# A change to a kernel

A Trainium2 kernel in raw Bass. Each change is traced through the code before it is run; then its result is given, and at the end why.

## The inputs

From the reference program:

~~~python
kernel_name = 'mk_gnn_preln_d1_gnn_r8_e1dc40'
_drawn_inputs = setup_inputs
def setup_inputs(seed: int=0):
    np.random.seed(seed)
    _w = jnp.asarray
    def _rec_inputs():
        import jax
        import jax.numpy as jnp
        _gk = jax.random.key(seed)
        x = -0.000202 + 1 * jax.random.normal(jax.random.fold_in(_gk, 1), (12500, 128), jnp.float32)
        src = jax.random.randint(jax.random.fold_in(_gk, 2), (200000,), 0, 12500, jnp.int32)
        dst = jax.random.randint(jax.random.fold_in(_gk, 3), (200000,), 0, 12500, jnp.int32)
        _o = jnp.argsort(dst, stable=True)
        src = src[_o]
        dst = dst[_o]
        edge_attr_128 = -8.16379e-05 + 0.999858 * jax.random.normal(jax.random.fold_in(_gk, 12), (200000, 128), jnp.float32)
        edge_weight = jax.random.uniform(jax.random.fold_in(_gk, 13), (200000,), jnp.float32, 0.0, 0.999998)
        return (x, src, dst, edge_attr_128, edge_weight)
    x, src, dst, edge_attr_128, edge_weight = _rec_inputs()
    def _L0_gnn_setup():
        import jax, jax.numpy as jnp
        import numpy as np
        N_NODES = 6250
        N_EDGES = 100000
        D = 128
        EPS = 1e-12
        key = jax.random.key(seed)
        ks = jax.random.split(key, 12)
        s = 1.0 / np.sqrt(D)
        return {'node_features': jax.random.normal(ks[0], (N_NODES, D), jnp.float32), 'edge_features': jax.random.normal(ks[1], (N_EDGES, D), jnp.float32), 'src': jax.random.randint(ks[2], (N_EDGES,), 0, N_NODES, jnp.int32), 'dst': jax.random.randint(ks[3], (N_EDGES,), 0, N_NODES, jnp.int32), 'edge_weight_raw': jax.random.uniform(ks[4], (N_EDGES,), jnp.float32), 'W_pool': jax.random.normal(ks[5], (D, D), jnp.float32) * s, 'b_pool': jnp.zeros((D,), jnp.float32), 'W1_self': jax.random.normal(ks[6], (D, D), jnp.float32) * s, 'W1_neigh': jax.random.normal(ks[7], (D, D), jnp.float32) * s, 'b1': jnp.zeros((D,), jnp.float32), 'W2_self': jax.random.normal(ks[8], (D, D), jnp.float32) * s, 'W2_neigh': jax.random.normal(ks[9], (D, D), jnp.float32) * s, 'b2': jnp.zeros((D,), jnp.float32)}
    _L0_gnn_all = _L0_gnn_setup()
    _L0_gnn_in = {k: v for k, v in _L0_gnn_all.items() if k in ('W_pool', 'b_pool', 'W1_self', 'W1_neigh', 'b1', 'W2_self', 'W2_neigh', 'b2')}
    del _L0_gnn_all
    return {'x': x, 'src': src, 'dst': dst, 'edge_attr_128': edge_attr_128, 'edge_weight': edge_weight, 'L0_gnn_W_pool': _L0_gnn_in['W_pool'], 'L0_gnn_b_pool': _L0_gnn_in['b_pool'], 'L0_gnn_W1_self': _L0_gnn_in['W1_self'], 'L0_gnn_W1_neigh': _L0_gnn_in['W1_neigh'], 'L0_gnn_b1': _L0_gnn_in['b1'], 'L0_gnn_W2_self': _L0_gnn_in['W2_self'], 'L0_gnn_W2_neigh': _L0_gnn_in['W2_neigh'], 'L0_gnn_b2': _L0_gnn_in['b2']}
def setup_inputs(seed=0):
    import zlib
    import numpy as np
    out = dict(_drawn_inputs(seed))
    spreads = {'L0_gnn_b_pool': (0.0, 0.8), 'L0_gnn_b1': (0.0, 0.8), 'L0_gnn_b2': (0.0, 0.1)}
    factors = {'edge_weight': 8.0, 'L0_gnn_W_pool': 8.0, 'L0_gnn_W1_neigh': 8.0, 'L0_gnn_W2_neigh': 8.0}
    for name, (base, spread) in spreads.items():
        noise = np.random.default_rng([zlib.crc32(name.encode()), seed]).standard_normal(out[name].shape)
        drawn = base * np.exp(spread * noise) if base else spread * noise
        out[name] = jnp.asarray(drawn.astype(out[name].dtype))
    for name, factor in factors.items():
        out[name] = (out[name] * factor).astype(out[name].dtype)
    return out
~~~

## The kernel

This version passes the check below. Parts that the changes do not touch are left out, as marked.

~~~python
from contextlib import ExitStack
import concourse.bass as bass
from concourse import mybir
P = 128
D = 128
N = 12500
E = 200000
NT = 98
NP = NT * P
TS = 1563
EP = TS * P
T = 16
NB = (TS + T - 1) // T
GT = 4
NGR = (NT + GT - 1) // GT
NG = 16
NX = 16
NS = 3
RW = D + 1
NRS = 3
K = 88
LOADS = [1, 1, 2, 4, 5, 6, 6]
NGX = NGR + K // GT
# ... lines 24 to 33 stand in the diff
NHOT = 4
def quad_steps(u):
    phase, t, n = QUADS[u]
    t = (t + n + 25) // 4 * 4
    while t % 16 == 8 or phase == 0 and any(t + i in XAT for i in range(4)):
        t += 4
    return range(t, t + 4)
def quad_mul(u):
    return QUADS[u][0] * TS + quad_steps(u)[-1] + 1
PICKS = {(phase, t + j * n // NJ): [] for phase, t, n in QUADS for j in range(NJ)}
for u, (phase, t, n) in enumerate(QUADS):
    for j in range(NJ):
        PICKS[phase, t + j * n // NJ].append((u, j))
SOURCES = {(phase, t // T - 3): u for u, (phase, t, n) in enumerate(QUADS)}
# ... lines 48 to 85 stand in the diff
    return XAT[t] if t in XAT else K + AT[t]
NEG = -1.0e38
TINY = 1e-12
ALU = mybir.AluOpType
ACT = mybir.ActivationFunctionType
F32 = mybir.dt.float32
BF16 = mybir.dt.bfloat16
I32 = mybir.dt.int32
TWO = 0x40000000
U8 = mybir.dt.uint8
def tiles_of(g):
    if g >= NGR:
        return range(NGR * GT + (g - NGR) * GT, NGR * GT + (g - NGR + 1) * GT)
    return range(g * GT, min(g * GT + GT, NT))
# ... lines 100 to 109 stand in the diff
assert max(OWN) + AHEAD < TS and OWN_FIRST > len(SPLIT) + AHEAD
def own_groups(b):
    return [g for g in range(3 * b, 3 * b + 3) if 0 <= g < NGR]
def own_load_block(g):
# ... lines 114 to 120 stand in the diff
    scan2 = nc.dram_tensor("scan2", (EP, D), F32).ap()
    own1tab = nc.dram_tensor("own1_tab", (NP, D), F32).ap()
    owntab = nc.dram_tensor("own_tab", (NP, D), F32).ap()
    codes = nc.dram_tensor("codes", (QN, 8 * P), BF16).ap()
    with ExitStack() as ctx:
        def sb(name, shape, dt=F32):
            return ctx.enter_context(nc.sbuf_tensor(name, shape, dt))
        def ps(name, shape, dt=F32):
            return ctx.enter_context(nc.psum_tensor(name, shape, dt))
        def sem(name):
            return ctx.enter_context(nc.semaphore(name))
# ... lines 132 to 140 stand in the diff
        TMP = S[:, NS - 1, :, :].rearrange("p t d -> p (t d)")[:, 0:TS]
        SRC = sb("SRC", [P, TS], I32)
        nh, nl = T * NT, T * P
        CP = sb("CP", [P, nh + nl])
        CUR = CP[:, 0:TS].bitcast(I32)
        PRV = CP[:, nh:nh + TS].bitcast(I32)
        HI = CP[:, 0:nh].bitcast(BF16).rearrange("p (k n t) -> p k n t", k=4, t=8)
        LO = CP[:, nh:nh + nl].bitcast(BF16).rearrange("p (k n t) -> p k n t", k=4, t=8)
        EW = sb("EW", [P, TS])
        M = sb("M", [P, TS])
        C = sb("C", [P, TS])
        WS = sb("WS", [P, TS])
        HL = sb("HL", [P, TS + 1])
        HB = HL[:, :].bitcast(BF16)[:, 0:TS]
        LB = HL[:, :].bitcast(BF16)[:, TS + 1:2 * TS + 1]
# ... lines 156 to 162 left out
        at = [0]
        def part(*shape):
# ... lines 165 to 167 left out
            at[0] += n
            assert at[0] <= K * D
            v = U[:, at[0] - n:at[0]]
# ... lines 171 to 175 left out
        LU = (K * D - at[0]) // (GT * P // 2) * GT
        LOU = U[:, at[0]:at[0] + LU * P // 2].bitcast(BF16).rearrange("p (n d) -> p n d", d=D)
# ... lines 178 to 192 left out
        qi = sb("qi", [P, 1], I32)
# ... lines 194 to 196 left out
        q = sb("q", [P, 1], I32)
        ac = sb("ac", [P, 1])
        eqf = sb("eqf", [P, 1])
        dg = S[:, NS - 1, :, :].rearrange("p t d -> p (t d)")[:, TS:TS + 2 * P].rearrange("p (k n) -> p k n", k=2)
# ... lines 201 to 205 left out
        iot = scr[:, :].bitcast(I32)
# ... lines 207 to 217 left out
        eidx = sb("eidx", [P, NT], I32)
# ... lines 219 to 225 left out
        ki = rn[:, :].bitcast(I32)
# ... lines 227 to 229 left out
        pR = [ps(f"pR{i}", [P, 512]) for i in range(2)]
# ... lines 231 to 243 left out
        s_st = sem("s_st")
        s_norm = sem("s_norm")
        s_tp = sem("s_tp")
        s_h0 = sem("s_h0")
        s_pm = sem("s_pm")
        s_feat = sem("s_feat")
        s_fst = [sem(f"s_fst{i}") for i in range(3)]
        s_v = sem("s_v")
        s_dg = sem("s_dg")
        s_bc = sem("s_bc")
# ... lines 254 to 263 stand in the diff
        s_ws = sem("s_ws")
        s_hl = sem("s_hl")
        s_m = sem("s_m")
        s_c = sem("s_c")
        s_sst = [sem(f"s_sst{i}") for i in range(NS)]
        s_oh = sem("s_oh")
        s_hist = sem("s_hist")
        s_hc = sem("s_hc")
        s_cum = sem("s_cum")
        s_e = sem("s_e")
# ... lines 274 to 291 left out
        s_hst = [sem(f"s_hst{i}") for i in range(3)]
        s_qt = sem("s_qt")
        s_qh = sem("s_qh")
        s_qp = sem("s_qp")
        s_qc = sem("s_qc")
        s_x2 = [sem(f"s_xx{i}") for i in range(3)]
        s_y = sem("s_y")
        s_si = [sem(f"s_si{i}") for i in range(2)]
        s_o2 = sem("s_o2")
        s_od = sem("s_od")
        s_ac = sem("s_ac")
        s_pq = sem("s_pq")
        s_qi = sem("s_qi")
# ... lines 305 to 311 stand in the diff
        def rows(tab, g):
            n = len(tiles_of(g))
            return tab[g * GT * P:(g * GT + n) * P, :].rearrange("(j p) d -> p j d", p=P)
        def uses(slot, n, of):
            return len(range(slot, of, n))
        def all_done(eng, sems, of, times=1):
            for i, s in enumerate(sems):
                eng.wait_ge(s, 16 * uses(i, len(sems), of) * times)
        def arrived(eng, sems, i, of=0, times=1):
            n = len(sems)
            eng.wait_ge(sems[i % n], 16 * (times * uses(i % n, n, of) + i // n + 1))
        iota2 = pC[:, :].bitcast(BF16).rearrange("p (n t) -> p n t", t=8)
        def bank(g):
            return g % 2 if g < NGR else 0
        def low_tile(phase, j):
            if phase == 0:
                return LO1[:, j, :]
            return LOU[:, j, :] if j < LU else LOH[:, j - LU, :]
        def third(phase, g, k):
            r = tiles_of(g)
            a, c = r[0], r[-1] + 1
            if k < 2:
                return AB[:, a:c, k, :]
# ... lines 335 to 340 stand in the diff
            second = (pR[0], pC)[QUADS[u][0]]
            return (pM[0][:, :, :].rearrange("p a b -> p (a b)"), second[:, :])[u % 2]
        def sources(phase):
            return (pR[1], pH)[phase][:, :]
        def raw(g):
            if g >= NGR:
                return XR[:, (g - NGR) * GT:(g - NGR + 1) * GT, :]
            return A[:, g * GT:g * GT + len(tiles_of(g)), :]
        def in_quad(bank, n):
            return bank[:, 0:n * P].rearrange("p (k n) -> p k n", k=n)
        def turned(g):
            return F[:, g % 3, :, :] if g >= NGR else raw(g)
        def projected(g):
            return raw(g) if g >= NGR else F[:, g % 3, 0:len(tiles_of(g)), :]
        def raw_arrived(eng, g):
            if g >= NGR:
                for i in range((g - NGR) * GT, (g - NGR + 1) * GT):
# ... lines 358 to 371 stand in the diff
            def load_x(g):
                sp.dma_start(X[:, g % 3, 0:len(tiles_of(g)), :], rows(x, g)).then_inc(s_x2[g % 3], 16)
            sp.dma_start(SRC[:, 0:K], src[:, 0:K]).then_inc(s_srcx, 16)
            g = 0
            for i, n in enumerate(LOADS):
                a, c = g * GT, min((g + n) * GT, NT)
                sp.dma_start(A[:, a:c, :], x[a * P:c * P, :].rearrange("(j p) d -> p j d", p=P)).then_inc(s_x[i], 16)
                g += n
                if i == 1:
                    sp.dma_start(W[:, 0, :], w_pool).then_inc(s_w, 16)
                    sp.dma_start(BB[:, :], b_pool.rearrange("(a d) -> a d", a=1).to_broadcast([P, D])).then_inc(s_bb, 16)
                if i == 3:
                    sp.dma_start(SRC[:, K:TS], src[:, K:TS]).then_inc(s_src, 16)
# ... lines 385 to 391 stand in the diff
            for i, w in enumerate((w1s, w1n, w2s, w2n)):
                sp.dma_start(W[:, i + 1, :], w).then_inc(s_b, 16)
            for g in range(NGR):
                sp.wait_ge(s_feat, g + 1)
# ... lines 396 to 418 stand in the diff
                    if (phase, b) in SOURCES:
                        load_sources(SOURCES[phase, b])
                    if phase == 0:
                        for g in own_groups(b - 3):
                            load_feat(g)
                        for g in own_groups(b - 1):
                            store_own1(g)
                    if phase:
                        for g in range(NGR):
                            if b == own_load_block(g):
# ... lines 429 to 438 stand in the diff
                    sp.dma_start(tab[:, r[0]:r[-1] + 1, :], SR[phase][:, b % NS, 0:len(r), 0:w])\
                        .then_inc(s_sst[b % NS], 16)
            def load_nodes(g):
                if g >= 3:
                    sp.wait_ge(s_qt, g - 2)
                sp.dma_start(RST[:, g % 3, 0:len(tiles_of(g)), :], rows(htab, g)).then_inc(s_ring[g % 3], 16)
            def store_own(g):
                sp.wait_ge(s_qc, g + 1)
                sp.dma_start(rows(owntab, g), F[:, g % 3, 0:len(tiles_of(g)), :]).then_inc(s_os[g % 3], 16)
            def load_own(g):
                sp.dma_start(RST[:, g % 3, 0:len(tiles_of(g)), :], rows(owntab, g)).then_inc(s_ring[g % 3], 16)
            def load_sources(u):
                phase = QUADS[u][0]
                if phase == 0:
                    sp.wait_ge(s_mul, max(t for t, i in XAT.items() if i * D < NT * P // 2 + 8 * P) + 1)
                else:
                    sp.wait_ge(s_hist, NB)
# ... lines 456 to 464 left out
            def load_feat(g):
# ... lines 466 to 468 left out
                sp.dma_start(raw(g), rows(feat, g)).then_inc(s_ring[g % 3], 16)
            def load_own1(g):
                if g >= 3:
                    sp.wait_ge(s_rst, g - 2)
                sp.dma_start(X[:, g % 3, 0:len(tiles_of(g)), :], rows(own1tab, g)).then_inc(s_ring[g % 3], 16)
# ... lines 474 to 477 left out
            for g in range(NGR):
                sp.wait_ge(s_hn, g + 1)
                sp.dma_start(rows(htab, g), A[:, g * GT:g * GT + len(tiles_of(g)), :])\
                    .then_inc(s_hst[g % 3], 16)
# ... lines 482 to 484 left out
            all_done(sp, s_os, NGR, 2)
# ... lines 486 to 489 left out
            for g in range(NGR):
                sp.wait_ge(s_y, g + 1)
                sp.dma_start(rows(out, g), F[:, g % 3, 0:len(tiles_of(g)), :]).then_inc(s_ost[g % 3], 16)
# ... lines 493 to 495 left out
            all_done(sp, s_ost, NGR)
        @block.gpsimd
        def _(pool):
# ... lines 499 to 503 left out
            pool.iota(qi[:, :], pattern=[[0, 1]], base=-1, channel_multiplier=TS).then_inc(s_cst, 1)
# ... lines 505 to 509 left out
            def gather(dst, table, idx, s):
                pool.indirect_dma_start(out=dst, out_offset=None, in_=table,
                                        in_offset=bass.IndirectOffsetOnAxis(ap=idx, axis=0)).then_inc(s, 16)
            def edge_phase(phase):
                table = (feat, htab)[phase]
                for t in [t for ph, t in GORD if ph == phase]:
                    n = slot_of(phase, t)
                    if n >= NG:
                        ph, before = GORD[n - NG]
                        pool.wait_ge(s_mul, ph * TS + before + 1)
                    c = column(t)
                    gather(G[:, n % NG, :], table, SRC[:, c:c + 1], s_g[n % NG])
            def fix_runs(phase):
                tab = (scan1, scan2)[phase]
                w = (RW, D)[phase]
                all_done(pool, s_sst, NB, phase + 1)
                if phase == 0:
                    pool.wait_ge(s_q, 1)
                gather(FR[:, 0:w], tab, q[:, 0:1], s_fg)
                pool.wait_ge(s_ff, phase + 1)
                pool.indirect_dma_start(out=tab, out_offset=bass.IndirectOffsetOnAxis(ap=q[:, 0:1], axis=0),
                                        in_=FR[:, 0:w], in_offset=None).then_inc(s_fs, 16)
                pool.wait_ge(s_fs, 16 * (phase + 1))
            def node_rows(phase):
                tab = (scan1, scan2)[phase]
# ... lines 535 to 537 left out
                for j in range(NT):
# ... lines 539 to 543 left out
                    gather(NR[:, g % NRS, j % GT, 0:w], tab, eidx[:, j:j + 1], s_n[j % (NRS * GT)])
            pool.wait_ge(s_srcx, 16)
            for t, i in XAT.items():
# ... lines 547 to 550 left out
            all_done(pool, s_fst, NGR)
# ... lines 552 to 554 left out
            all_done(pool, s_hst, NGR)
# ... lines 556 to 559 left out
        def _(act):
            def deviation(g):
                r = tiles_of(g)
# ... lines 563 to 565 left out
            def normalise(g):
                act.wait_ge(s_st, g + 1)
                for j in tiles_of(g):
# ... lines 569 to 573 left out
                act.activation(projected(g), projected(g), ACT.Relu).then_inc(s_feat, 1)
            act.wait_ge(s_v, 1)
            for i in range(NGR + 3):
                if i < NGR:
                    deviation(i)
                if 0 <= i - 1 < NGR:
                    normalise(i - 1)
                if 0 <= i - 3 < NGR:
                    rectify(i - 3)
# ... lines 583 to 616 stand in the diff
                else:
                    arrived(act, s_g, n)
                    v = G[:, n % NG, :]
                if t % 4 == 0 and (phase or t >= 8):
                    act.wait_ge(s_cmb, phase * TS + max(t - 4, 0))
                act.activation(scaled(t), v, ACT.Copy, scale=EW[:, t:t + 1]).then_inc(s_mul, 1)
                if (phase, t) in TAKEN:
                    u = TAKEN[phase, t]
# ... lines 625 to 638 stand in the diff
                    arrived(act, s_sst, b - NS)
                act.activation(S[:, b % NS, 0:len(r), D], WS[:, r[0]:r[-1] + 1], ACT.Copy).then_inc(s_wc, 1)
                if b == 1:
                    act.activation(HB[:, :], PRV, ACT.Copy)
                    act.activation(LB[:, :], CUR, ACT.Copy).then_inc(s_hl, 1)
                if 0 <= b - 1 < NGX - NGR:
                    deviation(NGR + b - 1)
                if 0 <= b - 2 < NGX - NGR:
                    normalise(NGR + b - 2)
                if 0 <= b - 5 < NGX - NGR:
                    rectify(NGR + b - 5)
            for g in range(NGR):
                r = tiles_of(g)
# ... lines 652 to 656 left out
                act.wait_ge(s_ssq, g + 1)
                act.activation(nr[:, r[0]:r[-1] + 1], ss[:, r[0]:r[-1] + 1], ACT.Sqrt).then_inc(s_nsq, 1)
                act.wait_ge(s_rn, g + 1)
                for j in r:
                    ins = act.activation(A[:, j, :], RST[:, g % 3, j % GT, :], ACT.Relu,
                                         scale=rn[:, j:j + 1])
                ins.then_inc(s_hn, 1)
            act.wait_ge(s_nt, NGR)
            all_done(act, s_hst, NGR)
# ... lines 666 to 671 stand in the diff
                            n = len(tiles_of(g))
                            act.wait_ge(s_qt, g + 1)
                            act.activation(NTT[:, g % 2, 0:n, :], in_quad(pR[0], n), ACT.Copy).then_inc(s_qh, 1)
        @block.vector
        def _(dve):
            chain = [0]
            def link(ins):
                chain[0] += 1
                ins.then_inc(s_v, 1)
# ... lines 681 to 683 left out
            def stats(g):
                raw_arrived(dve, g)
                for j in tiles_of(g):
                    ins = dve.bn_stats(st6[:, g % 2, j % GT, :], raw(g)[:, j % GT, :])
                link(ins)
                for j in tiles_of(g):
                    ins = dve.bn_aggr(mv[:, j, :], st6[:, g % 2, j % GT, :])
                ins.then_inc(s_var, 1)
            def scales(g):
                r = tiles_of(g)
# ... lines 694 to 698 left out
            def turn(g):
                dve.wait_ge(s_tp, g + 1)
                if g == NGR:
                    all_done(dve, s_fst, NGR)
                if g >= NGR + 3:
                    dve.wait_ge(s_pm, g - 2)
                dve.tensor_copy(turned(g), pT[bank(g)][:, 0:len(tiles_of(g)), :]).then_inc(s_h0, 1)
            def add_bias(g):
# ... lines 707 to 709 left out
                n = len(tiles_of(g))
# ... lines 711 to 713 left out
            for i in range(NGR + 3):
                if i < NGR:
                    stats(i)
                if 0 <= i - 1 < NGR:
                    scales(i - 1)
                if 0 <= i - 2 < NGR:
                    turn(i - 2)
                if 0 <= i - 3 < NGR:
                    add_bias(i - 3)
# ... lines 723 to 730 stand in the diff
                    link(dve.tensor_scalar(ints[:, 0:4 * P], ints[:, 4 * P:8 * P], P, None, ALU.add))
                    link(dve.tensor_scalar(ints, ints, 16, TWO, ALU.logical_shift_left, ALU.bitwise_or))
                    dve.tensor_copy(QB[0:QN, :], QX[0:QN, :]).then_inc(s_qe, 1)
            dve.wait_ge(s_ew, 16)
            dve.wait_ge(s_cst, 8)
            dve.wait_ge(s_c, 1)
            dve.wait_ge(s_qs, 16)
            def prelude():
                dve.tensor_copy(TMP[:, :], CUR[:, :])
                link(dve.tensor_copy(qb[:, :], qi[:, :]))
                dve.tensor_tensor(eqf[:, :], TMP[:, 0:1], TMP[:, TS - 1:TS], ALU.is_equal)
# ... lines 742 to 750 left out
                dve.tensor_scalar(kcode[:, :].bitcast(I32), ki[:, :].rearrange("p (j k) -> p j k", k=2)[:, :, 1],
                                  16, TWO, ALU.logical_shift_left, ALU.bitwise_or)
                dve.tensor_scalar(dg[:, 0, :], ident[:, :], ac[:, 0:1], None, ALU.mult)
                dve.tensor_scalar(dg[:, 1, :], ident[:, :], TMP[:, TS - 1:TS], None, ALU.mult).then_inc(s_dg, 1)
# ... lines 755 to 766 left out
            def combine(phase, t):
                b, i = t // T, t % T
                g = scaled(t)
                o = SR[phase][:, b % NS, i, 0:D]
                if i == 0 and b >= NS:
                    arrived(dve, s_sst, b - NS, phase * NB)
                elif i == 0 and phase:
                    dve.wait_ge(s_sst[b], 16 * uses(b, NS, NB))
                if t % 4 == 0:
                    dve.wait_ge(s_mul, phase * TS + min(t + 4, TS))
# ... lines 777 to 779 left out
                dve.wait_ge(s_cmb, phase * TS + t)
                prev = SR[phase][:, (t - 1) // T % NS, (t - 1) % T, 0:D]
# ... lines 782 to 802 left out
            def run_ends():
                dve.wait_ge(s_hist, NB)
# ... lines 805 to 827 left out
                dve.tensor_tensor(FR[:, 0:D], FR[:, 0:D], scr[:, :],
                                  (ALU.add, ALU.max)[phase == 0]).then_inc(s_ff, 1)
            def pick(u, j):
                phase, k = QUADS[u][0], u * NJ + j
                if j == 0:
                    arrived(dve, s_si, u)
                    dve.wait_ge(s_o2, k)
                    link(dve.tensor_copy(sources(phase), SE[phase][:, u % 2, :]))
                if k >= NHOT:
# ... lines 837 to 848 stand in the diff
                dve.tensor_tensor(raw(g), in_quad(pR[g % 2], n), BO[0][:, :].unsqueeze(1).to_broadcast([P, n, D]),
                                  ALU.add).then_inc(s_rc, 1)
            def keep_own(g):
                dve.wait_ge(s_qp, g + 1)
                if g >= 3:
                    arrived(dve, s_os, g - 3, NGR)
                n = len(tiles_of(g))
                dve.tensor_tensor(F[:, g % 3, 0:n, :], in_quad(pR[1], n),
                                  BO[1][:, :].unsqueeze(1).to_broadcast([P, n, D]), ALU.add).then_inc(s_qc, 1)
            def beside(b, i):
                if i == T - 1 and b == 0:
                    prelude()
                if i == 0 and b == H0:
                    dve.wait_ge(s_hl, 1)
                for k in hist_of(b):
                    if i == (3, 11)[k % 2]:
                        one_hots(k)
                if (b, i) == (HE + 1, 12):
                    run_ends()
                if (b, i) == (HE + 2, 6):
                    run_indices()
# ... lines 870 to 877 stand in the diff
                    stats(NGR + b - 1)
                if i == 7 and 0 <= b - 3 < NGX - NGR:
                    turn(NGR + b - 3)
                if i == 14 and 0 <= b - 4 < NGX - NGR:
                    add_bias(NGR + b - 4)
            for b in range(NB):
                for t in steps_of(b):
                    combine(0, t)
                    for u, j in PICKS.get((0, t), ()):
                        pick(u, j)
                    beside(b, t % T)
            carry(0)
            dve.wait_ge(s_od, K1)
            def node_scales(g):
                r = tiles_of(g)
# ... lines 893 to 899 left out
            def copy_rows(phase, g):
                n = len(tiles_of(g))
# ... lines 902 to 905 left out
            def add_scaled(phase, g, to):
                dve.wait_ge(s_mm, phase * NGR + g + 1)
                arrived(dve, s_ring, g, NGR, (1, 3)[phase])
                for j in tiles_of(g):
                    ins = dve.scalar_tensor_tensor(out=to[:, j % GT, :], in0=pM[g % 2][:, j % GT, :],
# ... lines 911 to 913 left out
            for i in range(NGR + 1):
# ... lines 915 to 919 left out
                if i < NGR:
                    node_scales(i)
                    copy_rows(0, i)
                if i >= 1:
                    r = tiles_of(i - 1)
                    c = slice(r[0], r[-1] + 1)
                    dve.wait_ge(s_nsq, i)
                    link(dve.tensor_scalar(nr[:, c], nr[:, c], TINY, None, ALU.max))
                    dve.reciprocal(rn[:, c], nr[:, c]).then_inc(s_rn, 1)
# ... lines 929 to 936 stand in the diff
                    pick(u, j)
            carry(1)
            for i in range(NGR + 1):
                if i >= 1:
                    g = i - 1
                    n = len(tiles_of(g))
                    link(add_scaled(1, g, pM[g % 2]))
                    arrived(dve, s_x2, g)
                    if g >= 3:
# ... lines 946 to 952 left out
        def _(pe):
            def project(o, lhs, w):
                return pe.matmul(o, lhs, W[:, w, :], start=True, stop=True)
            def turn(g):
# ... lines 957 to 959 left out
                for j in tiles_of(g):
                    ins = pe.transpose(pT[bank(g)][:, j % GT, :], raw(g)[:, j % GT, :], ident[:, :])
                ins.then_inc(s_tp, 1)
            def pool_features(g):
# ... lines 964 to 966 left out
                for j in tiles_of(g):
# ... lines 968 to 977 left out
            def histogram(k):
                pe.wait_ge(s_oh, k + 1)
                r = steps_of(k)
                for i, t in enumerate(r):
                    v = 2 * (k % 2) + i // 8
                    ins = pe.matmul(pH[:, 0:NT], LO[:, v, :, i % 8], HI[:, v, :, i % 8],
                                    start=(t == 0), stop=(t == TS - 1))
                ins.then_inc(s_hist, 1)
            def read_picked(u):
                pe.wait_ge(s_ac, u + 1)
                if u >= 1:
                    pe.wait_ge(s_mul, quad_mul(u - 1))
                for i in range(4):
                    ins = pe.transpose(pT[0][:, i, :], ROWS[QUADS[u][0]][:, i * P:(i + 1) * P], ident[:, :])
                ins.then_inc(s_pq, 1)
            def picks(phase, t):
                for u, j in PICKS.get((phase, t), ()):
# ... lines 995 to 1001 stand in the diff
                    for i in range(2):
                        hot = HOT[phase][:, k % NHOT, 4 * P * i:4 * P * (i + 1)]
                        v = 2 * j + i
                        pe.matmul(picked(u), AB[:, v, 0, :], hot, start=(v == 0), stop=False)
                        pe.matmul(picked(u), AB[:, v, 1, :], hot, start=False, stop=False)
                        ins = pe.matmul(picked(u), low_tile(phase, v), hot, start=False, stop=(v == NT - 1))
                    ins.then_inc(s_od, 1)
                if (phase, t) in READ:
                    read_picked(READ[phase, t])
            def project_own1(g):
                if g >= 2:
                    pe.wait_ge(s_rc, g - 1)
                n = len(tiles_of(g))
                for i, j in enumerate(tiles_of(g)):
                    ins = project(in_quad(pR[g % 2], n)[:, i, :], A[:, j, :], 1)
                ins.then_inc(s_rp, 1)
# ... lines 1018 to 1026 stand in the diff
                    if phase == 0:
# ... lines 1028 to 1034 stand in the diff
                    pe.wait_ge(s_dg, 1)
                    pe.matmul(pC[:, 0:P], ones[:, :], dg[:, 0, :], start=True, stop=True)
                    pe.matmul(pC[:, P:2 * P], ones[:, :], dg[:, 1, :], start=True, stop=True).then_inc(s_bc, 1)
                if 0 <= b - 3 < NGX - NGR:
                    turn(NGR + b - 3)
                if 0 <= b - 4 < NGX - NGR:
                    pool_features(NGR + b - 4)
                for g in own_groups(b):
# ... lines 1043 to 1050 stand in the diff
                    if t == T * (HE + 2):
                        pe.wait_ge(s_hc, 1)
                        pe.matmul(pC[:, 256:256 + NT], upper[:, :], deg[:, :], start=True, stop=True)
                        pe.matmul(pC[:, 0:NT], ones[:, :], deg[:, :], start=True,
                                  stop=True).then_inc(s_cum, 1)
            def carry(phase):
                pe.wait_ge(s_cmb, (phase + 1) * TS)
                last = TS - 1
                pe.transpose(pC[:, 0:P], SR[phase][:, last // T % NS, last % T, 0:D], ident[:, :]).then_inc(s_lt, 1)
                pe.wait_ge(s_cx, phase + 1)
                pe.transpose(pC[:, P:2 * P], CX[:, 0:P], ident[:, :]).then_inc(s_cp, 1)
            def node_stage(phase, read):
                for g in range(NGR):
                    k = phase * NGR + g
                    for j in tiles_of(g):
# ... lines 1066 to 1071 left out
                    for j in tiles_of(g):
# ... lines 1073 to 1077 left out
            def turn_own(g):
# ... lines 1079 to 1081 left out
                n = len(tiles_of(g))
                for i in range(n):
                    ins = pe.transpose(in_quad(pR[0], n)[:, i, :], RST[:, g % 3, i, :], ident[:, :])
                ins.then_inc(s_qt, 1)
            def project_own(g):
                pe.wait_ge(s_qh, g + 1)
                if g >= 1:
                    pe.wait_ge(s_qc, g)
                n = len(tiles_of(g))
                for i in range(n):
                    ins = project(in_quad(pR[1], n)[:, i, :], NTT[:, g % 2, i, :], 3)
# ... lines 1093 to 1099 stand in the diff
                    g = OWN[t + AHEAD]
                    if g < NGR:
                        turn_own(g)
                    if g >= 1:
# ... lines 1104 to 1110 stand in the diff
    import concourse.bacc as bacc
    from concourse.bass_utils import run_bass_kernel_spmd
    def filled(a, before, n, value):
        a = np.asarray(a)
        o = np.full((n,) + a.shape[1:], value, a.dtype)
        o[before:before + a.shape[0]] = a
        return o
    dstx = filled(dst, 1, EP + 1, N)
    dstx[0] = -1
# ... lines 1120 to 1127 stand in the diff
    arrays, args = {}, []
    for name, a in zip(_NAMES, given):
        a = np.ascontiguousarray(np.asarray(a))
        arrays[f"in_{name}"] = a
        args.append(nc.dram_tensor(f"in_{name}", a.shape, mybir.dt.from_np(a.dtype), kind="ExternalInput").ap())
    out = nc.dram_tensor("out_0", (NP, D), F32, kind="ExternalOutput").ap()
    build(nc, *args, out)
    r = run_bass_kernel_spmd(nc, [arrays], core_ids=[0])
    return r.results[0]["out_0"][:N]
~~~

## The check

Each version is built for the chip and then run in the instruction-level simulator with its race detector on. The run must end, and the outputs must be finite and agree with the reference within bounds. A version can fail by a data race, a semaphore race, a deadlock, NaN or inf, wrong values, a read of memory that it has not written, or a refusal by the build. The simulator fills memory that was never written with NaN and refuses most reads of bytes that still belong to an earlier tile.

## Change 1, to the kernel above

~~~diff
--- before.py
+++ after.py
@@ -24,10 +24,10 @@
 XAT = {128 + 6 * i: i for i in range(K)}
 SEQ = [t for t in range(TS) if t not in XAT]
 NJ = NT // 2
-SPL = 76
+SPL = 40
 SPL1 = 160
-Q1 = [(0, 568 + 68 * i, 68) for i in range(14)]
-Q2 = [(1, SPL + 62 * i, 62) for i in range(22)]
+Q1 = [(0, 568 + 64 * i, 64) for i in range(15)]
+Q2 = [(1, SPL + 59 * i, 59) for i in range(25)]
 QUADS = Q1 + Q2
 QN = len(QUADS)
 K1 = len(Q1) * NJ
@@ -48,38 +48,17 @@
 TAKEN = {(phase, t + n + 7): u for u, (phase, t, n) in enumerate(QUADS)}
 READ = {(phase, t + n + 11): u for u, (phase, t, n) in enumerate(QUADS)}
 SPLIT = [(g, k) for r in range(0, NGR, 2) for k in range(3) for g in range(r, min(r + 2, NGR))]
-SPLIT_AT = {gk: n for n, gk in enumerate(SPLIT)}
-assert len(SPLIT) < SPL
-SPLIT_STEPS = {SPL1 + 4 * n: n for n in range(len(SPLIT))}
+SPLIT_STEPS = [{n: SPL1 + 4 * n for n in range(len(SPLIT))}, {n: n // 2 for n in range(len(SPLIT))}]
+SPLIT_PLACES = [{t: [n for n in places if places[n] == t] for t in places.values()} for places in SPLIT_STEPS]
+assert max(SPLIT_PLACES[1]) < SPL
+SCALAR_LAG = 6
 PAT = {(QUADS[u][0], t): (u, i) for u in range(QN) for i, t in enumerate(quad_steps(u))}
-RL = 16
-CH = P // RL
-NGS = 2
-STEPS = (SEQ, range(TS))
-PER = 6.9
-RATE = 1.4
-def chunk_block(phase, c):
-    return STEPS[phase][int(PER * c)] // T
-def row_block(phase, m):
-    return (STEPS[phase][int(P * (m + 1) / RATE)] + 8 + T - 1) // T
-ROWT = [(phase, T * (chunk_block(phase, CH * k + CH - 1) + 2) + 9) for phase in range(2) for k in range(26)]
-ROWA = [(phase, T * row_block(phase, m) + 11) for phase in range(2) for m in range((15, 16)[phase])]
-RAT = {pt: k for k, pt in enumerate(ROWT)}
-AAT = {pt: m for m, pt in enumerate(ROWA)}
-NRT = [len([1 for ph, t in ROWT if ph == phase]) for phase in range(2)]
-NRA = [len([1 for ph, t in ROWA if ph == phase]) for phase in range(2)]
-ROWORD = ROWT
-ROWORDA = ROWA
-ORDER = [{t: n for n, t in enumerate(steps)} for steps in STEPS]
-BYROW = {**RAT, **AAT}
-assert all(t < TS and t not in XAT and (phase, t) not in PAT for phase, t in BYROW)
-assert len(BYROW) == len(RAT) + len(AAT) <= P
-GORD = [(0, t) for t in SEQ if (0, t) not in PAT and (0, t) not in BYROW] + \
-    [(1, t) for t in range(TS) if (1, t) not in PAT and (1, t) not in BYROW]
+GORD = [(0, t) for t in SEQ if (0, t) not in PAT] + [(1, t) for t in range(TS) if (1, t) not in PAT]
 SLOT = {pt: n for n, pt in enumerate(GORD)}
 AT = {t: n for n, t in enumerate(SEQ)}
 H0 = 3
 HE = 92
+HS = 34
 def slot_of(phase, t):
     return SLOT.get((phase, t))
 def column(t):
@@ -100,10 +79,10 @@
 def steps_of(b):
     return range(b * T, min(b * T + T, TS))
 def hist_of(b):
-    early = 2 * (30 - H0)
-    if b < 30:
+    early = 2 * (HS - H0)
+    if b < HS:
         return [k for k in (2 * (b - H0), 2 * (b - H0) + 1) if k >= 0]
-    return [k for k in range(early, NB) if 30 + (k - early) * (HE - 30) // (NB - early) == b]
+    return [k for k in range(early, NB) if HS + (k - early) * (HE - HS) // (NB - early) == b]
 AHEAD = 16
 OWN_FIRST, OWN_EACH = 120, 57
 OWN = {OWN_FIRST + OWN_EACH * g: g for g in range(NGR + 1)}
@@ -114,7 +93,7 @@
     return (OWN_FIRST + OWN_EACH * g - AHEAD) // T - 2
 def own_store_block(g):
     return (OWN_FIRST + OWN_EACH * (g + 1)) // T + 1
-def build(nc, x, src, srcq, srcr, dstx, ew, w_pool, b_pool, w1s, w1n, b1, w2s, w2n, b2, out):
+def build(nc, x, src, srcq, dstx, ew, w_pool, b_pool, w1s, w1n, b1, w2s, w2n, b2, out):
     feat = nc.dram_tensor("feat_tab", (NP, D), F32).ap()
     htab = nc.dram_tensor("h_tab", (NP, D), F32).ap()
     scan1 = nc.dram_tensor("scan1", (EP, RW), F32).ap()
@@ -132,9 +111,6 @@
         A = sb("A", [P, NT, D])
         AB = A[:, :, :].rearrange("p n d -> p (n d)").bitcast(BF16).rearrange("p (n k d) -> p n k d", k=2, d=D)
         G = sb("G", [P, NG, D])
-        GR = sb("GR", [P, NGS, D])
-        GA = sb("GA", [P, NGS, D])
-        IX = sb("IX", [P, P], I32)
         S = sb("S", [P, NS, T, RW])
         S2 = S[:, :, :, :].rearrange("p n t d -> p n (t d)")[:, :, 0:T * D].rearrange("p n (t d) -> p n t d", d=D)
         SR = (S, S2)
@@ -254,10 +230,6 @@
         s_q = sem("s_q")
         s_g = [sem(f"s_g{i}") for i in range(NG)]
         s_xg = [sem(f"s_xg{i}") for i in range(NX)]
-        s_row = [sem(f"s_row{i}") for i in range(NGS)]
-        s_arow = [sem(f"s_arow{i}") for i in range(NGS)]
-        s_ixl = sem("s_ixl")
-        s_ix = sem("s_ix")
         s_mul = sem("s_mul")
         s_cmb = sem("s_cmb")
         s_wc = sem("s_wc")
@@ -305,7 +277,7 @@
         s_qe = sem("s_qe")
         s_qs = sem("s_qs")
         s_sp = sem("s_sp")
-        s_sd = sem("s_sd")
+        s_sd = [sem(f"s_sd{i}") for i in range(2)]
         s_ring = [sem(f"s_ring{i}") for i in range(3)]
         s_os = [sem(f"s_os{i}") for i in range(3)]
         s_ost = [sem(f"s_ost{i}") for i in range(3)]
@@ -335,6 +307,9 @@
             if phase == 0:
                 return LO1[:, a:c, :]
             return LOU[:, a:c, :] if c <= LU else LOH[:, a - LU:c - LU, :]
+        def split_done(eng, phase, g, k):
+            before = phase * 3 * len(range(g % 2, NGR, 2))
+            eng.wait_ge(s_sd[g % 2], before + 3 * (g // 2) + k + 1)
         def scaled(t):
             return (pT, pM)[t // 4 % 2][1][:, t % 4, :]
         def picked(u):
@@ -358,14 +333,6 @@
                     arrived(eng, s_xg, i)
             else:
                 eng.wait_ge(s_x[max(i for i in range(len(LOADS)) if sum(LOADS[:i]) <= g)], 16)
-        flat = [tab.rearrange("n d -> (n d)").bitcast(U8) for tab in (feat, htab)]
-        def row_offsets(eng, k, p, name):
-            regs = [eng.alloc_register(f"{name}{k}_{p + r}") for r in range(RL)]
-            eng.load(regs, IX[k:k + 1, p:p + RL])
-            return regs
-        def fetch_row(eng, to, phase, reg, s):
-            at = eng.snap(reg, donate=True)
-            eng.dma_start(to.bitcast(U8), flat[phase][bass.ds(at, 4 * D)].rearrange("(a d) -> a d", a=1)).then_inc(s, 16)
         block = ctx.enter_context(nc.Block())
         @block.sync
         def _(sp):
@@ -385,7 +352,6 @@
                     sp.dma_start(CUR[:, :], dstx[1:EP + 1].rearrange("(p t) -> p t", p=P)).then_inc(s_dst, 16)
                     sp.dma_start(PRV[:, :], dstx[0:EP].rearrange("(p t) -> p t", p=P)).then_inc(s_dst, 16)
                     sp.dma_start(EW[:, :], ew.rearrange("(p t) -> p t", p=P)).then_inc(s_ew, 16)
-                    sp.dma_start(IX[:, :], srcr).then_inc(s_ixl, 16)
                     sp.dma_start(QX[0:QN, 4 * P:8 * P].bitcast(I32), srcq).then_inc(s_qi, 16)
             for i, b in enumerate((b1, b2)):
                 sp.dma_start(BO[i][:, :], b.rearrange("(a d) -> a d", a=1).to_broadcast([P, D])).then_inc(s_b, 16)
@@ -396,23 +362,9 @@
                 sp.dma_start(rows(feat, g), F[:, g % 3, 0:len(tiles_of(g)), :]).then_inc(s_fst[g % 3], 16)
             sp.wait_ge(s_qe, 1)
             sp.dma_start(codes, QB[0:QN, :]).then_inc(s_qs, 16)
-            ahead = []
-            def load_chunk(phase, c):
-                ahead[:] = row_offsets(sp, phase * NRT[0] + c // CH, c % CH * RL, "row")
-            def fetch_chunk(phase, c):
-                k, i = phase * NRT[0] + c // CH, c % CH
-                if i == 0 and k >= NGS:
-                    ph, before = ROWORD[k - NGS]
-                    sp.wait_ge(s_mul, ph * TS + before + 1)
-                for r in range(RL):
-                    p = i * RL + r
-                    fetch_row(sp, GR[p:p + 1, k % NGS, :], phase, ahead[r], s_row[k % NGS])
             def store_blocks(phase):
                 w = RW if phase == 0 else D
                 tab = (scan1 if phase == 0 else scan2).rearrange("(p t) d -> p t d", p=P)
-                if phase == 0:
-                    sp.wait_ge(s_ix, 1)
-                load_chunk(phase, 0)
                 all_done(sp, (s_fst, s_hst)[phase], NGR)
                 for b in range(NB):
                     r = steps_of(b)
@@ -429,10 +381,6 @@
                                 load_nodes(g)
                             if b == own_store_block(g):
                                 store_own(g)
-                    for c in [c for c in range(CH * NRT[phase]) if chunk_block(phase, c) == b]:
-                        fetch_chunk(phase, c)
-                        if c + 1 < CH * NRT[phase]:
-                            load_chunk(phase, c + 1)
                     sp.wait_ge(s_cmb, phase * TS + r[-1] + 1)
                     if phase == 0:
                         sp.wait_ge(s_wc, b + 1)
@@ -583,34 +531,12 @@
                 if i == 13:
                     act.wait_ge(s_m, 1)
                     act.activation(C[:, :], M[:, :], ACT.Identity, scale=-NEG, bias=neg[:, 0:1]).then_inc(s_c, 1)
-            ahead = []
-            def fetch_rows(phase, t):
-                if t not in ORDER[phase]:
-                    return
-                n = ORDER[phase][t]
-                for q in [q for q in range(int(RATE * n), int(RATE * (n + 1))) if q < P * NRA[phase]]:
-                    k, p = phase * NRA[0] + q // P, q % P
-                    if p == 0 and k >= NGS:
-                        ph, before = ROWORDA[k - NGS]
-                        act.wait_ge(s_mul, ph * TS + before + 1)
-                    if p % RL == 0:
-                        ahead[:] = row_offsets(act, len(RAT) + k, p, "arow")
-                    fetch_row(act, GA[p:p + 1, k % NGS, :], phase, ahead[p % RL], s_arow[k % NGS])
             def multiply(phase, t):
-                fetch_rows(phase, t)
                 n = slot_of(phase, t)
                 if (phase, t) in PAT:
                     u, i = PAT[phase, t]
                     act.wait_ge(s_pq, u + 1)
                     v = pT[0][:, i, :]
-                elif (phase, t) in RAT:
-                    k = RAT[phase, t]
-                    act.wait_ge(s_row[k % NGS], 16 * P * (k // NGS + 1))
-                    v = GR[:, k % NGS, :]
-                elif (phase, t) in AAT:
-                    k = AAT[phase, t]
-                    act.wait_ge(s_arow[k % NGS], 16 * P * (k // NGS + 1))
-                    v = GA[:, k % NGS, :]
                 elif n is None:
                     act.wait_ge(s_feat, NGR + XAT[t] // GT + 1)
                     v = XR[:, XAT[t], :]
@@ -625,14 +551,23 @@
                     act.wait_ge(s_od, (u + 1) * NJ)
                     act.wait_ge(s_pq, u)
                     act.activation(ROWS[phase], picked(u), ACT.Copy).then_inc(s_ac, 1)
+            def split(phase, t):
+                for n in SPLIT_PLACES[phase].get(t - SCALAR_LAG, ()):
+                    g, k = SPLIT[n]
+                    if g % 2 == 0:
+                        act.wait_ge(s_sp, phase * len(SPLIT) + n + 1)
+                        if phase == 0:
+                            act.wait_ge(s_mul, t + 1)
+                        act.activation(third(phase, g, k), in_quad(pR[0], len(tiles_of(g))),
+                                       ACT.Copy).then_inc(s_sd[0], 1)
             act.wait_ge(s_ew, 16)
             act.wait_ge(s_h0, NGR)
-            act.wait_ge(s_ix, 1)
             all_done(act, s_fst, NGR)
             for b in range(NB):
                 r = steps_of(b)
                 for t in r:
                     multiply(0, t)
+                    split(0, t)
                 if b == 0:
                     act.wait_ge(s_ws, 1)
                 if b >= NS:
@@ -666,6 +601,7 @@
             for b in range(NB):
                 for t in steps_of(b):
                     multiply(1, t)
+                    split(1, t)
                     if t in OWN:
                         g = OWN[t]
                         if g < NGR:
@@ -723,8 +659,6 @@
                 if i == 12:
                     dve.wait_ge(s_dst, 32)
                     dve.tensor_tensor(M[:, :], CUR[:, :], PRV[:, :], ALU.is_equal).then_inc(s_m, 1)
-                    dve.wait_ge(s_ixl, 16)
-                    dve.tensor_scalar(IX[:, :], IX[:, :], 9, None, ALU.logical_shift_left).then_inc(s_ix, 1)
                 if i == 14:
                     dve.wait_ge(s_qi, 16)
                     ints = QX[0:QN, :].bitcast(I32)
@@ -837,12 +771,14 @@
                     dve.wait_ge(s_od, max(phase * K1, k - NHOT + 1))
                 dve.tensor_scalar(HOT[phase][:, k % NHOT, :], sources(phase).bitcast(BF16), kcode[:, j:j + 1], None,
                                   ALU.is_equal).then_inc(s_o2, 1)
-            def split(phase, n):
-                g, k = SPLIT[n]
-                if n == 0 and phase:
-                    all_done(dve, s_hst, NGR)
-                dve.wait_ge(s_sp, phase * len(SPLIT) + n + 1)
-                dve.tensor_copy(third(phase, g, k), in_quad(pR[g % 2], len(tiles_of(g)))).then_inc(s_sd, 1)
+            def split(phase, t):
+                for n in SPLIT_PLACES[phase].get(t, ()):
+                    g, k = SPLIT[n]
+                    if g % 2:
+                        if (phase, g, k) == (1, 1, 0):
+                            all_done(dve, s_hst, NGR)
+                        dve.wait_ge(s_sp, phase * len(SPLIT) + n + 1)
+                        dve.tensor_copy(third(phase, g, k), in_quad(pR[1], len(tiles_of(g)))).then_inc(s_sd[1], 1)
             def add_own1(g):
                 dve.wait_ge(s_rp, g + 1)
                 n = len(tiles_of(g))
@@ -870,8 +806,7 @@
                 for n, g in enumerate(own_groups(b)):
                     if i == 4 * n + 2:
                         add_own1(g)
-                if T * b + i in SPLIT_STEPS:
-                    split(0, SPLIT_STEPS[T * b + i])
+                split(0, T * b + i)
                 if i == 1 and 0 <= b - 2 < NGX - NGR:
                     scales(NGR + b - 2)
                 if i == 5 and 0 <= b - 1 < NGX - NGR:
@@ -929,8 +864,7 @@
             dve.wait_ge(s_b, 96)
             for t in range(TS):
                 combine(1, t)
-                if t < len(SPLIT):
-                    split(1, t)
+                split(1, t)
                 if OWN.get(t, 0) >= 1:
                     keep_own(OWN[t] - 1)
                 for u, j in PICKS.get((1, t), ()):
@@ -995,7 +929,8 @@
                     k = u * NJ + j
                     if k == 0:
                         pe.wait_ge(s_add, NGX)
-                        pe.wait_ge(s_sd, len(SPLIT))
+                        split_done(pe, 0, NGR - 1, 2)
+                        split_done(pe, 0, NGR - 2, 2)
                     if j == 0 and u >= 2:
                         pe.wait_ge(s_ac, u - 1)
                     pe.wait_ge(s_o2, k + 1)
@@ -1018,9 +953,8 @@
             def split(phase, n):
                 g, k = SPLIT[n]
                 o = in_quad(pR[g % 2], len(tiles_of(g)))
-                done = phase * len(SPLIT)
                 if k:
-                    pe.wait_ge(s_sd, done + SPLIT_AT[g, k - 1] + 1)
+                    split_done(pe, phase, g, k - 1)
                     pe.matmul(o, nident[:, :], third(phase, g, k - 1), start=False, stop=True,
                               skip_group_check=True).then_inc(s_sp, 1)
                 else:
@@ -1028,7 +962,7 @@
                         pe.wait_ge(s_rc, NGR)
                         arrived(pe, s_ring, g)
                     if g >= 2:
-                        pe.wait_ge(s_sd, done + SPLIT_AT[g - 2, 2] + 1)
+                        split_done(pe, phase, g - 2, 2)
                     pe.matmul(o, ident[:, :], raw(g), start=True, stop=True).then_inc(s_sp, 1)
             for b in range(NB):
                 if b == 1:
@@ -1043,8 +977,8 @@
                     project_own1(g)
                 for t in steps_of(b):
                     picks(0, t)
-                    if t in SPLIT_STEPS:
-                        split(0, SPLIT_STEPS[t])
+                    for n in SPLIT_PLACES[0].get(t, ()):
+                        split(0, n)
                     for k in hist_of(b):
                         if t % T == (7, 15)[k % 2]:
                             histogram(k)
@@ -1093,7 +1027,8 @@
                 ins.then_inc(s_qp, 1)
             for n in range(len(SPLIT)):
                 split(1, n)
-            pe.wait_ge(s_sd, 2 * len(SPLIT))
+            split_done(pe, 1, NGR - 1, 2)
+            split_done(pe, 1, NGR - 2, 2)
             for t in range(TS):
                 picks(1, t)
                 if t + AHEAD in OWN:
@@ -1104,7 +1039,7 @@
                         project_own(g - 1)
             carry(1)
             node_stage(1, s_y)
-_NAMES = ["x", "src", "srcq", "srcr", "dstx", "ew", "w_pool", "b_pool", "w1s", "w1n", "b1", "w2s", "w2n", "b2"]
+_NAMES = ["x", "src", "srcq", "dstx", "ew", "w_pool", "b_pool", "w1s", "w1n", "b1", "w2s", "w2n", "b2"]
 def kernel(x, src, dst, edge_attr_128, edge_weight, L0_gnn_W_pool, L0_gnn_b_pool, L0_gnn_W1_self,
            L0_gnn_W1_neigh, L0_gnn_b1, L0_gnn_W2_self, L0_gnn_W2_neigh, L0_gnn_b2):
     import numpy as np
@@ -1120,8 +1055,7 @@
     order = sorted(range(TS), key=column)
     srcs = filled(src, 0, EP, 0).reshape(P, TS)
     srcq = np.stack([srcs[:, list(quad_steps(u))].T.reshape(-1) for u in range(QN)])
-    srcr = filled(np.stack([srcs[:, t] for _, t in BYROW]), 0, P, 0)
-    given = [filled(x, 0, NP, 0), srcs[:, order], srcq, srcr, dstx, filled(edge_weight, 0, EP, 0),
+    given = [filled(x, 0, NP, 0), srcs[:, order], srcq, dstx, filled(edge_weight, 0, EP, 0),
              L0_gnn_W_pool, L0_gnn_b_pool, L0_gnn_W1_self, L0_gnn_W1_neigh, L0_gnn_b1,
              L0_gnn_W2_self, L0_gnn_W2_neigh, L0_gnn_b2]
     nc = bacc.Bacc("TRN2", target_bir_lowering=False, num_devices=1)
~~~

### Trace

1. The diff in order, without judgement.
 - `SPL` goes from 76 to 40. Q1 becomes 15 quads of 64 steps and Q2 25 quads of 59.
 - `SPLIT_STEPS` and `SPLIT_PLACES` are per-phase tables, with `SCALAR_LAG = 6`.
 - The row-fetch tables, `GR`, `GA`, `IX`, `s_row`, `s_arow`, `s_ixl`, `s_ix` and `srcr` go. `GORD` keeps the row steps.
 - `HS = 34` replaces 30 in `hist_of`.
 - `s_sd` becomes two semaphores, read through `split_done`.
 - Sync loses its row fetches.
 - Scalar gains `split(phase, t)`, which copies even groups out of `pR[0]`. Vector keeps odd groups from `pR[1]`.
 - Tensor waits through `split_done`, and places phase-0 splits by table.

2. Counts for `s_sd`. NGR = 25, so there are 13 even and 12 odd groups. Scalar adds 39 per phase and Vector 36. `split_done(pe, 0, 24, 2)` waits for 3*12+3 = 39 and `split_done(pe, 0, 23, 2)` for 36. In phase 1, `before` is 39 or 36, giving 78 and 72. Each semaphore has one incrementing engine, so the counts close.

3. Does the bank `pR[0]` stay ordered in phase 0? n=0 (group 0, k=0) is written at Tensor step 160 and read by Scalar at step 166 after `s_sp` >= 1. n=2 waits for `s_sd[0]` >= 1 before its matmul. n=6 (group 2, k=0) waits for 3. For the last, n=74 waits for `split_done(0,24,1)` = 38. The bank is handed over by semaphores every time.

4. Scalar's new write targets. `third` with k < 2 writes `AB`, which aliases `A`; the raw group was read by the matmul whose `s_sp` count is waited for. With k = 2 in phase 0 it writes `LO1`. The load wait on XAT columns suggests that `LO1` overlies the start of `XR`, though its definition is left out. Under that reading, group g reaches column 2g+1, last multiplied at step 134+12g, and Scalar writes at 182+12g after `act.wait_ge(s_mul, t + 1)`. That count comes from its own completed multiply, so the overlay is ordered.

5. Can phase 0 lock up around splits? Scalar at 166+4n waits for Tensor's split at 160+4n. Earlier histogram waits there need Vector steps before 160+4n, whose `s_mul` needs reach at most 160+4n, already issued. The tail n=72,73,74 is all group 24: Tensor at 456 needs Scalar's n=73 at 458, Scalar's multiply 456 needs `s_cmb` >= 452, and Vector reaches that freely. No cycle.

6. Phase-1 split order. Places are n//2, so Vector waits at t for n=2t+1. Tensor's n=2t needs Scalar's n=2t-2, issued after multiply t+5. Scalar's largest combine need there is TS+t+1, which combine t has supplied. The tail at places 36 and 37 runs on Scalar at 42 and 43. This closes exactly. The maximum place 37 is below `SPL` = 40, so the assert holds.

7. `hist_of`: early = 62, so blocks 3 to 33 take k=0..61. Then k=62 falls in block 34 and k=97 in 34+35*58//36 = 90. Every k appears once, in order, before block 93 where `run_ends` waits for NB = 98.

8. Quads in phase 0. The first is 568..632, with `quad_steps` at 656..659, past the last XAT step 650. The last starts at 1464, with picked steps 1552..1555, below 1563. `TAKEN` is 1535 and `READ` 1539. Splits end at 462 on Scalar, before `pR[1]` is used by picks at 568 and `pR[0]` at 632. Picks also wait for both final `split_done` values. Fine.

9. Removed waits. `s_ix` protected only `IX`; its readers are gone with it. `all_done(act, s_fst, NGR)` and Sync's `all_done` remain. The former row steps are now in `GORD`, and `column(t)` covers every step, so the gathers have indices.

10. Quads in phase 1. The first is QUADS[15] = (1, 40, 59). Who loads its sources? The table is `SOURCES = {(phase, t // T - 3): u ...}`. With T = 16, 40//16 = 2 and 2-3 = -1, so the key is (1, -1). The old value gave 76//16-3 = 1. Sync issues loads only at `if (phase, b) in SOURCES: load_sources(SOURCES[phase, b])` inside `for b in range(NB)`, with b = 0..97. Key (1, -1) is never matched. Could an omitted line load u=15? The omitted lines are unchanged, and in the passing version quad loading was already covered by the block loop. No printed line does it.

11. Follow the consumer. At t=40 in phase 1, `PICKS[1, 40]` contains (15, 0). Vector runs `pick(15, 0)`, whose first act is `arrived(dve, s_si, u)`: `s_si[1]` >= 16*(15//2+1) = 128. Odd quads 1,3,...,13 are seven loads. With one 16-count load per quad (the increment line is left out, but `arrived` assumes it), the value is 112.

12. Might a later load fill the count? u=16 starts at 99, block 6-3 = 3, on `s_si[0]`. u=17 starts at 158, block 9-3 = 6, on `s_si[1]`. To reach block 3, Sync must pass block 2's `sp.wait_ge(s_cmb, phase * TS + r[-1] + 1)`, which is TS+48. Vector stands after combine(1, 40), with `s_cmb` = TS+41. Sync stops at block 2, and the u=17 load is never issued. Scalar then stops on `s_cmb` and Tensor on `s_o2`. The loop is closed.

13. The remaining phase-1 numbers: the last quad starts at 1456, `TAKEN` 1522, `READ` 1526, picked steps 1540..1543. These are in range but are never reached.

14. Weighing: the split handover between Scalar and Vector closes on its semaphores, and no earlier race was found in phase 0. The missing source load for quad 15 is certain on every schedule, from `t // T - 3` being -1. The forecast is that the run stops in phase 1 at step 40, with Vector waiting for `s_si[1]`.

Verdict before the run: it deadlocks (chance of passing: 3 in 100).

### Result

The version deadlocked.

~~~text
DeadlockException: Deadlock detected!
simulate(): machine quiescent with 44 timeline(s) still parked — deadlock:
  core 0 I-18505: parked on SemWait { wait: SyncWait { sync_type: semaphore, id: 164, ant_name: Some("s_cmb"), wait_mode: sem_ge_imm, wait_value: Some(1607), wait_reg: None }, receive_overhead_ns: 8 }
  core 0 I-29579: parked on SemWait { wait: SyncWait { sync_type: semaphore, id: 219, ant_name: Some("s_si1"), wait_mode: sem_ge_imm, wait_value: Some(128), wait_reg: None }, receive_overhead_ns: 11 }
  core 0 I-44317: parked on SemWait { wait: SyncWait { sync_type: semaphore, id: 220, ant_name: Some("s_o2"), wait_mode: sem_ge_imm, wait_value: Some(736), wait_reg: None }, receive_overhead_ns: 29 }
[cut]
~~~

## Trying a fix

Steps 10 to 12 found this fault. `s_si1` waiting for 128 is quad 15's missing load, `s_cmb` at 1607 is TS+44, wanted beyond step 40, and `s_o2` at 736 is its first pick. Key (1, -1) must become block 0; raising `SPL` would undo the change.

~~~diff
--- before.py
+++ after.py
@@ -45,5 +45,5 @@
     for j in range(NJ):
         PICKS[phase, t + j * n // NJ].append((u, j))
-SOURCES = {(phase, t // T - 3): u for u, (phase, t, n) in enumerate(QUADS)}
+SOURCES = {(phase, max(t // T - 3, 0)): u for u, (phase, t, n) in enumerate(QUADS)}
 TAKEN = {(phase, t + n + 7): u for u, (phase, t, n) in enumerate(QUADS)}
 READ = {(phase, t + n + 11): u for u, (phase, t, n) in enumerate(QUADS)}
~~~

Key (1, 0) is unique, since quad 16 has key (1, 3). Sync issues quad 15's load before block 0's `s_cmb` wait, and `s_hist` has reached NB by then, so `s_si1` can reach 128. The load now comes one block earlier than the old first one; the new risk is an overlay behind left-out lines. The phase-0 node stage has been drained through `s_hn` and `s_hst` by then. Later phase-1 quads have not yet run, so a hidden second fault stays possible but looks unlikely. Chance of passing: 86 in 100.

The patched version passed the check.

The run confirms that the one-line patch cures the fault: quad 15's load is issued at block 0 and both phases finish (simulator only, not run on a chip). It gives up one block of that load's lead. "raising `SPL` would undo the change" is false: 48 already gives block 0 and would take back only part. Left-out overlays were named only as a risk. No other key of `SOURCES` goes negative.

## Why change 1 failed

The deciding rule comes from the code: a wait whose increment is never issued cannot end, and a table key outside `for b in range(NB)` issues nothing. Before the change `SPL = 76` gave 76 // 16 - 3 = 1, which kept the first phase-1 key of `SOURCES` in range. The Trainium skill's page on debugging hangs names unsatisfiable semaphore waits as a usual cause, so a chip would hang too (not run).

The trace in hindsight. The forecast was right. Step 10 decided it and holds; steps 11 and 12 followed it to the stop and hold. Step 4's general formula misses the last group: group 24 has two tiles, so under that step's reading it covers only column 48, multiplied at step 416, and Scalar writes it at 462, not 470; the order still holds. The message does not name the engines, but its waits fit Scalar and Tensor stopping as step 12 says. Step 11 assumed one increment of 16 per source load, a left-out line; the parked wait and the pass of the patched version support it. Step 4 rested on left-out lines for where `LO1` lies. The patched version keeps the split handover, which settles that handover for the simulator only.

To carry over. When a schedule constant moves work earlier, recompute every table key derived by subtracting a lead from it, and check that each key, above all the first of each phase, falls inside the loop that looks it up. A negative block key silently drops a load whose semaphore wait remains.
